# A change to a kernel

A Trainium2 kernel in Tile. Each change is traced through the code before it is run; then its result is given, and at the end why.

## The kernel

This version passes the check below. Parts that the changes do not touch are left out, as marked.

~~~python
import math
from contextlib import ExitStack
import concourse.bass as bass
import concourse.tile as tile
from concourse import mybir
# ... lines 6 to 11 stand in the diff
ALU = mybir.AluOpType
AX = mybir.AxisListType
PSUM = bass.MemoryType.PSUM
P = 128
PACK = 8
BITS = 4
MAXQ = 15
# ... lines 19 to 45 stand in the diff
    D = wo.shape[0]
    INTER = g_qw.shape[1]
    NTOK = B * S
    TB = 512
    NB = NTOK // TB
    TPB = TB // P
    KC = H // P
    FC = (INTER + P - 1) // P
    NCB = (INTER + CB - 1) // CB
    FPB = CB // P
    QT = S // P
    BPS = S // TB
# ... lines 58 to 74 stand in the diff
        w = min(CB, INTER - n * CB)
        for kc in range(KC):
# ... lines 77 to 83 stand in the diff
    bo_sb = const.tile([P, H], F32, tag="bo", name="bo_sb")
    bqk_sb = const.tile([P, 2], F32, tag="bqk", name="bqk_sb")
    bv_sb = const.tile([P, D], F32, tag="bv", name="bv_sb")
    def norm_t(blk):
        mv = small.tile([P, TPB, 2], F32, tag="mv", name=f"mv_{blk}")
        for i in range(TPB):
            st = small.tile([P, 6], F32, tag="st", name=f"st_{blk}_{i}")
            nc.vector.bn_stats(st, xt[blk * TPB + i])
            nc.vector.bn_aggr(mv[:, i, :], st)
        ve = small.tile([P, TPB], F32, tag="ve", name=f"ve_{blk}")
        nc.vector.tensor_scalar(ve, mv[:, :, 1], EPS, None, ALU.add)
        sd = small.tile([P, TPB], F32, tag="sd", name=f"sd_{blk}")
        nc.scalar.activation(sd, ve, AF.Sqrt)
        r0 = small.tile([P, TPB], F32, tag="r0", name=f"r0_{blk}")
        nc.vector.reciprocal(r0, sd)
        t = small.tile([P, TPB], F32, tag="t", name=f"t_{blk}")
        nc.vector.tensor_mul(t, r0, r0)
        nc.vector.tensor_mul(t, t, ve)
        nc.vector.tensor_scalar(t, t, -0.5, 1.5, ALU.mult, ALU.add)
        r = small.tile([P, TPB], F32, tag="r", name=f"r_{blk}")
        nc.vector.tensor_mul(r, r0, t)
        xnT = xnp.tile([P, KC, TB], F32, tag="xnT", name=f"xnT_{blk}")
        for i in range(TPB):
            xn = xnp.tile([P, H], F32, tag="xn", name=f"xn_{blk}_{i}")
            nc.vector.tensor_scalar(
                xn, xt[blk * TPB + i], mv[:, i, 0:1], r[:, i : i + 1], ALU.subtract, ALU.mult
            )
            pt = ps_tr.tile([P, KC, P], F32, tag="tr", name=f"pt_{blk}_{i}")
            for kc in range(KC):
                nc.tensor.transpose(pt[:, kc, :], xn[:, kc * P : (kc + 1) * P], ident)
            nc.vector.tensor_copy(xnT[:, :, i * P : (i + 1) * P], pt)
        return xnT
    def gate_up(blk, xnT, dq=None):
        for fc in range(FC):
            w = fw(fc)
            n, c = fc // FPB, (fc % FPB) * P
            gu = ps_mm.tile([P, 2 * TB], F32, tag="mm", name=f"gu_{blk}_{fc}")
            for half, wt in ((0, wg), (1, wu)):
                for kc in range(KC):
                    nc.tensor.matmul(
                        gu[:w, half * TB : (half + 1) * TB],
                        wt[kc, n][:, c : c + w],
                        xnT[:, kc, :],
                        start=(kc == 0),
                        stop=(kc == KC - 1),
                    )
                if dq is not None:
                    dq(fc, half)
            sg = xnp.tile([P, TB], F32, tag="sg", name=f"sg_{blk}_{fc}")
            nc.scalar.activation(sg[:w], gu[:w, 0:TB], AF.Silu)
            nc.vector.tensor_mul(hT[fc][:w], sg[:w], gu[:w, TB : 2 * TB])
    def down(blk, store):
        for i in range(TPB):
            t = blk * TPB + i
            po = ps_acc.tile([P, H], F32, tag="acc", name=f"po_{blk}_{i}")
            for fc in range(FC):
                w = fw(fc)
                nc.tensor.matmul(
                    po,
                    hT[fc][:w, i * P : (i + 1) * P],
                    wd[fc][:w],
                    start=(fc == 0),
                    stop=(fc == FC - 1),
                )
            nc.vector.scalar_tensor_tensor(xt[t], po, 0.5, xt[t], ALU.mult, ALU.add)
            if store:
                nc.sync.dma_start(of[t * P : (t + 1) * P, :], xt[t])
# ... lines 151 to 163 stand in the diff
            gno = prep.tile([NP, 1], I32, tag="gno", name="gno")
            gnf = prep.tile([NP, 1], F32, tag="gnf", name="gnf")
            ng = prep.tile([NP, 1], F32, tag="ng", name="ng")
            ng1 = prep.tile([NP, 1], F32, tag="ng1", name="ng1")
            nc.vector.memset(idx, 0)
            nc.vector.memset(qz, 0)
            nc.gpsimd.memset(s_all, 0.0)
            nc.gpsimd.memset(gno, -1)
            nc.gpsimd.memset(ng, float(NG["g"]))
            nc.gpsimd.memset(ng[64:NP], float(NG["d"]))
            for p0, sc, zz, ix in GW.values():
                G, K = sc.shape[0], ix.shape[0]
                nc.sync.dma_start(idx[p0 : p0 + G, :K], ix.partition_broadcast(G))
                nc.sync.dma_start(qz[p0 : p0 + G, : zz.shape[1]], zz)
                nc.sync.dma_start(s_all[p0 : p0 + G, : sc.shape[1]], sc)
                nc.gpsimd.iota(gno[p0 : p0 + G], pattern=[[0, 1]], base=0, channel_multiplier=1)
            nc.vector.tensor_copy(gnf, gno)
            nc.vector.tensor_scalar(ng1, ng, -1.0, None, ALU.add)
            nc.gpsimd.iota(sh, pattern=[[0, 1]], base=0, channel_multiplier=1)
            nc.vector.tensor_scalar(sh, sh, PACK - 1, 2, ALU.bitwise_and, ALU.logical_shift_left)
            nc.vector.tensor_scalar(neg, idx, 0.0, ng, ALU.is_lt, ALU.mult)
            nc.vector.tensor_tensor(oh, idx, neg, ALU.add)
            nc.vector.tensor_scalar(oh, oh, 0.0, ng1, ALU.max, ALU.min)
            nc.vector.tensor_scalar(oh, oh, gnf, None, ALU.is_equal)
            nc.vector.tensor_copy(ohb, oh)
            zi = idx.rearrange("g (c j) -> g c j", j=PACK)
            for j in range(PACK):
                nc.vector.tensor_scalar(
# ... lines 192 to 199 stand in the diff
            qw = qws[which]
            ncol = qw.shape[1]
# ... lines 202 to 215 stand in the diff
            ps = ps_tr.tile([P, CB], F32, tag="tr", name=f"ps_{nm}")
            pz = ps_acc.tile([P, CB], F32, tag="acc", name=f"pz_{nm}")
            krow = slice(kc * P, kc * P + rows)
            nc.tensor.matmul(
                pz[:rows, :w], ohb[p0 : p0 + G, krow], z_all[p0 : p0 + G, c0 : c0 + w], start=True, stop=True
            )
# ... lines 222 to 228 stand in the diff
            return [
                lambda which=which, kc=kc, wt=wt: dequant(which, kc, n * CB, wt[kc, n])
                for which, wt in (("g", wg), ("u", wu))
                for kc in range(KC)
            ]
# ... lines 234 to 241 stand in the diff
            for j, work in enumerate(todo):
                slot = (n - 1) * FPB * 2 + j * FPB * 2 // len(todo)
                slots.setdefault(slot, []).append(work)
        for fc in range(FC):
            slots.setdefault(2 * fc + 1, []).append(lambda fc=fc: dequant("d", fc, 0, wd[fc]))
        def dq_slot(fc, half):
            for work in slots.get(2 * fc + half, []):
                work()
        gate_up(0, xnT, dq_slot)
        nc.sync.dma_start(wqkv_sb, wqkv.rearrange("(kc p) f -> p kc f", p=P))
        nc.sync.dma_start(wo_sb, wo)
        nc.sync.dma_start(bo_sb, bo.partition_broadcast(P))
        nc.sync.dma_start(bv_sb, bqkv[2 * D : 3 * D].partition_broadcast(P))
        nc.sync.dma_start(bqk_sb, bqkv[0 : 2 * D].rearrange("(t p) -> p t", p=P))
    att_x = {}
    for blk in range(NB):
        if blk:
            gate_up(blk, xnT)
        if blk + 1 < NB:
            xnT = norm_t(blk + 1)
        else:
# ... lines 263 to 269 stand in the diff
            for j in range(BPS):
                xa = att_x[b0 + j]
                for nm, col, dst in (("q", 0, qT), ("k", 1, kT)):
                    pq = ps_acc.tile([P, TB], F32, tag="acc", name=f"p{nm}_{b}_{j}")
                    for kc in range(KC):
                        nc.tensor.matmul(
                            pq,
                            wqkv_sb[:, kc, col * D : (col + 1) * D],
                            xa[:, kc, :],
                            start=(kc == 0),
                            stop=(kc == KC - 1),
                        )
                    tt = att.tile([P, TB], F32, tag=f"{nm}{j}", name=f"{nm}T_{b}_{j}")
                    nc.vector.tensor_scalar(tt, pq, bqk_sb[:, col : col + 1], None, ALU.add)
                    dst.append(tt)
                pv = ps_acc.tile([P, TPB, D], F32, tag="acc", name=f"pv_{b}_{j}")
                for i in range(TPB):
                    for kc in range(KC):
                        nc.tensor.matmul(
                            pv[:, i, :],
                            xa[:, kc, i * P : (i + 1) * P],
                            wqkv_sb[:, kc, 2 * D : 3 * D],
                            start=(kc == 0),
                            stop=(kc == KC - 1),
# ... lines 294 to 298 left out
            def scores(i):
                sc = ps_mm.tile([P, S], F32, tag="mm", name=f"sc_{b}_{i}")
# ... lines 301 to 305 left out
                mx = small.tile([P, 1], F32, tag="mx", name=f"mx_{b}_{i}")
                nc.vector.tensor_reduce(mx, sc, AX.X, ALU.max)
                nmx = small.tile([P, 1], F32, tag="nmx", name=f"nmx_{b}_{i}")
                nc.vector.tensor_scalar(nmx, mx, -ISD, None, ALU.mult)
                pr = attp.tile([P, S], F32, tag="pr", name=f"pr_{b}_{i}")
                sm = small.tile([P, 1], F32, tag="sm", name=f"sm_{b}_{i}")
                nc.scalar.activation(pr, sc, AF.Exp, bias=nmx, scale=ISD, accum_out=sm)
                rs = small.tile([P, 1], F32, tag="rs", name=f"rs_{b}_{i}", bufs=QT)
                nc.vector.reciprocal(rs, sm)
                xi = xt[b * QT + i]
                nc.gpsimd.tensor_tensor(xi, xi, bo_sb, ALU.add)
                return pr, rs
            def probs_t(i, pr):
                c = (i % TPB) * P
                for g in range(QT // 4):
                    pt = ps_tr.tile([P, 4, P], F32, tag="tr", name=f"ppt_{b}_{i}_{g}")
                    for kk in range(4):
                        kt = 4 * g + kk
# ... lines 324 to 328 left out
            def attend(j, rss):
                po = ps_acc.tile([P, TB], F32, tag="acc", name=f"pav_{b}_{j}")
                for kt in range(QT):
                    nc.tensor.matmul(
# ... lines 333 to 336 left out
                        stop=(kt == QT - 1),
                    )
                oT = attp.tile([P, TB], F32, tag="oT", name=f"oT_{b}_{j}")
                nc.vector.tensor_copy(oT, po)
                for i in range(TPB):
                    t = b * QT + j * TPB + i
                    pw = ps_acc.tile([P, H], F32, tag="acc", name=f"pw_{b}_{j}_{i}")
                    nc.tensor.matmul(pw, oT[:, i * P : (i + 1) * P], wo_sb, start=True, stop=True)
                    nc.vector.scalar_tensor_tensor(xt[t], pw, rss[i], xt[t], ALU.mult, ALU.add)
            state = {}
            for i in range(QT + 1):
                if i < QT:
                    state[i] = scores(i)
                if i == 2:
                    if b + 1 < B:
                        for j in range(BPS):
                            att_x[b0 + BPS + j] = norm_t(b0 + BPS + j)
                    else:
                        xnT = norm_t(0)
                if i > 0:
                    probs_t(i - 1, state[i - 1][0])
                    if i % TPB == 0:
                        attend(i // TPB - 1, [state[m][1] for m in range(i - TPB, i)])
    for blk in range(NB):
        gate_up(blk, xnT)
# ... lines 362 to 367 stand in the diff
    "L0_ffn_up_qweight", "L0_ffn_up_scales", "L0_ffn_up_qzeros", "L0_ffn_up_g_idx",
    "L0_ffn_down_qweight", "L0_ffn_down_scales", "L0_ffn_down_qzeros", "L0_ffn_down_g_idx",
]
_OUTS = [((2, 1024, 512), "float32")]
def kernel(**inputs):
    import numpy as _np
    import concourse.bacc as _bacc
    import concourse.tile as _tile
    from concourse import mybir as _mybir
    from concourse.bass_utils import run_bass_kernel_spmd as _run
    nc = _bacc.Bacc("TRN2", target_bir_lowering=False, num_devices=1)
    arrays, args = {}, []
    for name in _INS:
        a = _np.ascontiguousarray(inputs[name])
        arrays[f"in_{name}_dram"] = a
        args.append(nc.dram_tensor(f"in_{name}_dram", a.shape, _mybir.dt.from_np(a.dtype), kind="ExternalInput").ap())
    for i, (shape, dtype) in enumerate(_OUTS):
        dt = _mybir.dt.from_np(_np.dtype(dtype))
        args.append(nc.dram_tensor(f"out_{i}_dram", shape, dt, kind="ExternalOutput").ap())
    with _tile.TileContext(nc) as tc:
        macaron_block(tc, *args)
# ... lines 389 to 391 left out
~~~

## The check

Each version is built for the chip and then run in the instruction-level simulator with its race detector on. The run must end, and the outputs must be finite and agree with the reference within bounds. A version can fail by a data race, a semaphore race, a deadlock, NaN or inf, wrong values, a read of memory that it has not written, or a refusal by the build. The simulator fills memory that was never written with NaN and refuses most reads of bytes that still belong to an earlier tile. Tile gives a tile its slot at its first write; tiles of one tag take their slots in the order in which the code first writes them, while other ready work may be reordered; a deadlock over slots is found when the kernel is built.

## Change 1, to the kernel above

~~~diff
--- before.py
+++ after.py
@@ -6,6 +6,7 @@
 from concourse.masks import make_identity
 from concourse._compat import with_exitstack
 F32 = mybir.dt.float32
+F16 = mybir.dt.float16
 BF16 = mybir.dt.bfloat16
 I32 = mybir.dt.int32
 AF = mybir.ActivationFunctionType
@@ -19,27 +20,9 @@
 EPS = 1e-5
 CB = 512
 @with_exitstack
-def macaron_block(
-    ctx: ExitStack,
-    tc: tile.TileContext,
-    x: bass.AP,
-    wqkv: bass.AP,
-    bqkv: bass.AP,
-    wo: bass.AP,
-    bo: bass.AP,
-    g_qw: bass.AP,
-    g_sc: bass.AP,
-    g_qz: bass.AP,
-    g_idx: bass.AP,
-    u_qw: bass.AP,
-    u_sc: bass.AP,
-    u_qz: bass.AP,
-    u_idx: bass.AP,
-    d_qw: bass.AP,
-    d_sc: bass.AP,
-    d_qz: bass.AP,
-    d_idx: bass.AP,
-    out: bass.AP,
+def general_block(
+    ctx: ExitStack, tc, x, wqkv, bqkv, wo, bo, g_qw, g_sc, g_qz, g_idx, u_qw, u_sc, u_qz, u_idx,
+    d_qw, d_sc, d_qz, d_idx, out, xt, ident,
 ):
     nc = tc.nc
     B, S, H = x.shape
@@ -58,17 +41,13 @@
     ISD = 1.0 / math.sqrt(D)
     def fw(fc):
         return min(P, INTER - fc * P)
-    xf = x.flatten_outer_dims()
     of = out.flatten_outer_dims()
-    const = ctx.enter_context(tc.tile_pool(name="const", bufs=1))
-    xnp = ctx.enter_context(tc.tile_pool(name="xnp", bufs=2))
-    small = ctx.enter_context(tc.tile_pool(name="small", bufs=4))
-    ps_mm = ctx.enter_context(tc.tile_pool(name="ps_mm", bufs=2, space=PSUM))
-    ps_acc = ctx.enter_context(tc.tile_pool(name="ps_acc", bufs=2, space=PSUM))
-    ps_tr = ctx.enter_context(tc.tile_pool(name="ps_tr", bufs=2, space=PSUM))
-    ident = const.tile([P, P], F32, tag="ident", name="ident")
-    make_identity(nc, ident)
-    xt = [const.tile([P, H], F32, tag=f"x{i}", name=f"x{i}") for i in range(NTOK // P)]
+    const = ctx.enter_context(tc.tile_pool(name="g_const", bufs=1))
+    xnp = ctx.enter_context(tc.tile_pool(name="g_xnp", bufs=2))
+    small = ctx.enter_context(tc.tile_pool(name="g_small", bufs=4))
+    ps_mm = ctx.enter_context(tc.tile_pool(name="g_ps_mm", bufs=2, space=PSUM))
+    ps_acc = ctx.enter_context(tc.tile_pool(name="g_ps_acc", bufs=2, space=PSUM))
+    ps_tr = ctx.enter_context(tc.tile_pool(name="g_ps_tr", bufs=2, space=PSUM))
     wg = {}
     wu = {}
     for n in range(NCB):
@@ -77,7 +56,9 @@
             wg[kc, n] = const.tile([P, w], F32, tag=f"wg{kc}_{n}", name=f"wg{kc}_{n}")
             wu[kc, n] = const.tile([P, w], F32, tag=f"wu{kc}_{n}", name=f"wu{kc}_{n}")
     wd = [const.tile([P, H], F32, tag=f"wd{fc}", name=f"wd{fc}") for fc in range(FC)]
-    hG = [const.tile([P, 4, TB], F32, tag=f"hG{g}", name=f"hG{g}") for g in range((FC + 3) // 4)]
+    hG = [
+        const.tile([P, min(4, FC - 4 * g), TB], F32, tag=f"hG{g}", name=f"hG{g}") for g in range((FC + 3) // 4)
+    ]
     hT = [hG[fc // 4][:, fc % 4, :] for fc in range(FC)]
     wqkv_sb = const.tile([P, KC, 3 * D], F32, tag="wqkv", name="wqkv_sb")
     wo_sb = const.tile([P, H], F32, tag="wo", name="wo_sb")
@@ -151,13 +132,13 @@
     GW = {"g": (0, g_sc, g_qz, g_idx), "u": (32, u_sc, u_qz, u_idx), "d": (64, d_sc, d_qz, d_idx)}
     NG = {k: v[1].shape[0] for k, v in GW.items()}
     NP = 64 + NG["d"]
-    with tc.tile_pool(name="dqc", bufs=1) as dqc, tc.tile_pool(name="dqp", bufs=2) as dqp:
+    with tc.tile_pool(name="g_dqc", bufs=1) as dqc, tc.tile_pool(name="g_dqp", bufs=2) as dqp:
         s_all = dqc.tile([NP, INTER], F32, tag="s_all", name="s_all")
         z_all = dqc.tile([NP, INTER], BF16, tag="z_all", name="z_all")
         oh = dqc.tile([NP, INTER], F32, tag="oh", name="oh")
         ohb = dqc.tile([NP, INTER], BF16, tag="ohb", name="ohb")
         sh = dqc.tile([P, 1], I32, tag="sh", name="sh")
-        with tc.tile_pool(name="prep", bufs=1) as prep:
+        with tc.tile_pool(name="g_prep", bufs=1) as prep:
             qz = prep.tile([NP, INTER // PACK], I32, tag="qz", name="qz")
             idx = prep.tile([NP, INTER], I32, tag="idx", name="idx")
             neg = prep.tile([NP, INTER], F32, tag="neg", name="neg")
@@ -192,8 +173,6 @@
                     zi[:, :, j], qz, BITS * j, MAXQ, ALU.logical_shift_right, ALU.bitwise_and
                 )
             nc.vector.tensor_scalar(z_all, idx, 1.0, None, ALU.add)
-        for i in range(TPB):
-            nc.sync.dma_start(xt[i], xf[i * P : (i + 1) * P, :])
         qws = {"g": g_qw, "u": u_qw, "d": d_qw}
         def dequant(which, kc, c0, dest):
             p0, G = GW[which][0], NG[which]
@@ -202,14 +181,14 @@
             rows = min(P, qw.shape[0] * PACK - kc * P)
             w = dest.shape[1]
             nm = f"{which}_{kc}_{c0}"
-            raw = dqp.tile([P, CB], I32, tag="raw", name=f"raw_{nm}", bufs=4)
+            raw = dqp.tile([P, CB], I32, tag="raw", name=f"raw_{nm}", bufs=2)
             src = bass.AP(
                 tensor=qw.tensor,
                 offset=qw.offset + kc * (P // PACK) * ncol + c0,
                 ap=[[ncol, rows // PACK], [0, PACK], [1, w]],
             )
             nc.sync.dma_start(raw[:rows, :w], src)
-            q = dqp.tile([P, CB], I32, tag="q", name=f"q_{nm}")
+            q = dqp.tile([P, CB], I32, tag="q", name=f"q_{nm}", bufs=1)
             nc.vector.tensor_scalar(
                 q[:rows, :w], raw[:rows, :w], sh[:rows], MAXQ, ALU.logical_shift_right, ALU.bitwise_and
             )
@@ -222,7 +201,7 @@
             nc.tensor.matmul(
                 ps[:rows, :w], oh[p0 : p0 + G, krow], s_all[p0 : p0 + G, c0 : c0 + w], start=True, stop=True
             )
-            qd = dqp.tile([P, CB], F32, tag="qd", name=f"qd_{nm}")
+            qd = dqp.tile([P, CB], F32, tag="qd", name=f"qd_{nm}", bufs=1)
             nc.vector.tensor_tensor(qd[:rows, :w], q[:rows, :w], pz[:rows, :w], ALU.subtract)
             nc.vector.tensor_tensor(dest[:rows], qd[:rows, :w], ps[:rows, :w], ALU.mult)
         def col_block(n):
@@ -234,8 +213,6 @@
         for work in col_block(0):
             work()
         xnT = norm_t(0)
-        for i in range(TPB, NTOK // P):
-            nc.sync.dma_start(xt[i], xf[i * P : (i + 1) * P, :])
         slots = {}
         for n in range(1, NCB):
             todo = col_block(n)
@@ -263,7 +240,7 @@
             for j in range(BPS):
                 att_x[j] = norm_t(j)
         down(blk, False)
-    with tc.tile_pool(name="att", bufs=1) as att, tc.tile_pool(name="attp", bufs=2) as attp:
+    with tc.tile_pool(name="g_att", bufs=1) as att, tc.tile_pool(name="g_attp", bufs=2) as attp:
         for b in range(B):
             b0 = b * BPS
             qT, kT, v = [], [], []
@@ -362,6 +339,528 @@
         if blk + 1 < NB:
             xnT = norm_t(blk + 1)
         down(blk, True)
+SMIN, SMAX = 2.0**-14, 2.0**-6
+XS = 2.0**10
+HS = 2.0
+QS = 2.0**4
+WS = 2.0**10
+OS = 2.0**-24
+LNP = 14 * math.log(2.0)
+class Fast:
+    def __init__(self, tc, ins, out):
+        self.tc, self.nc = tc, tc.nc
+        (self.x, self.wqkv, self.bqkv, self.wo, self.bo, self.g_qw, self.g_sc, self.g_qz, self.g_idx,
+         self.u_qw, self.u_sc, self.u_qz, self.u_idx, self.d_qw, self.d_sc, self.d_qz, self.d_idx) = ins
+        self.out = out
+        self.B, self.S, self.H = self.x.shape
+        self.D = self.wo.shape[0]
+        self.INTER = self.g_qw.shape[1]
+        self.NTOK = self.B * self.S
+        self.KC = self.H // P
+        self.FC = (self.INTER + P - 1) // P
+        self.GD = self.d_sc.shape[0]
+        self.NU = self.NTOK // 512
+        self.blocks = [(0, 256), (256, 512), (768, 512), (1280, self.INTER - 1280)]
+        self.n_act = 0
+    def fw(self, fc):
+        return min(P, self.INTER - fc * P)
+    def before(self, const, ctx):
+        nc, tc = self.nc, self.tc
+        KC, FC, H, INTER, GD = self.KC, self.FC, self.H, self.INTER, self.GD
+        FCP = FC * P
+        xf = self.x.flatten_outer_dims()
+        pre = ctx.enter_context(tc.tile_pool(name="pre", bufs=1))
+        pps = ctx.enter_context(tc.tile_pool(name="pre_ps", bufs=1, space=PSUM))
+        ga = pre.tile([P, 2, KC], I32, name="ga")
+        gd = pre.tile([32, INTER // 32], I32, name="gd")
+        sc = pre.tile([P, 3, INTER * KC // P], F32, name="sc")
+        nc.sync.dma_start(ga[:, 0, :], self.g_idx.rearrange("(p j) -> p j", p=P))
+        nc.sync.dma_start(ga[:, 1, :], self.u_idx.rearrange("(p j) -> p j", p=P))
+        nc.sync.dma_start(gd, self.d_idx.rearrange("(p j) -> p j", p=32))
+        nsc = INTER * KC // P
+        nsd = GD * H // P
+        nc.scalar.dma_start(sc[:, 0, :], self.g_sc.rearrange("g c -> (g c)").rearrange("(p j) -> p j", p=P))
+        nc.scalar.dma_start(sc[:, 1, :], self.u_sc.rearrange("g c -> (g c)").rearrange("(p j) -> p j", p=P))
+        nc.vector.memset(sc[:, 2, :], SMAX)
+        nc.scalar.dma_start(
+            sc[:, 2, 0:nsd], self.d_sc.rearrange("g c -> (g c)").rearrange("(p j) -> p j", p=P)
+        )
+        NP = 64 + GD
+        self.gw = {"g": (0, KC), "u": (32, KC), "d": (64, GD)}
+        s_all = pre.tile([64, FCP], F32, name="s_all")
+        qz = pre.tile([NP, INTER // PACK], I32, name="qz")
+        nc.gpsimd.memset(qz, 0)
+        nc.gpsimd.memset(s_all[:, INTER:FCP], 1.0)
+        for k, s, z in (("g", self.g_sc, self.g_qz), ("u", self.u_sc, self.u_qz), ("d", self.d_sc, self.d_qz)):
+            p0, G = self.gw[k]
+            if k != "d":
+                nc.sync.dma_start(s_all[p0 : p0 + G, :INTER], s)
+            nc.scalar.dma_start(qz[p0 : p0 + G, : z.shape[1]], z)
+        self.xp = [const.tile([P, 2, H], F32, tag=f"x{i}", name=f"x{i}") for i in range(self.NTOK // P // 2)]
+        for i in range(self.NTOK // P):
+            eng = nc.sync if i % 2 == 0 else nc.scalar
+            eng.dma_start(self.xp[i // 2][:, i % 2, :], xf[i * P : (i + 1) * P, :])
+        self.xt = [self.xp[i // 2][:, i % 2, :] for i in range(self.NTOK // P)]
+        self.ident = const.tile([P, P], F32, tag="ident", name="ident")
+        make_identity(nc, self.ident)
+        ea = pre.tile([P, 2, KC], I32, name="ea")
+        ed = pre.tile([32, INTER // 32], I32, name="ed")
+        nc.gpsimd.iota(ea, pattern=[[0, 2], [1, KC]], base=0, channel_multiplier=KC)
+        nc.gpsimd.iota(ed, pattern=[[1, INTER // 32]], base=0, channel_multiplier=INTER // 32)
+        nc.vector.tensor_scalar(ea, ea, 7, None, ALU.logical_shift_right)
+        nc.vector.tensor_scalar(ed, ed, 7, None, ALU.logical_shift_right)
+        bad = pre.tile([P, 4], F32, name="bad")
+        nea = pre.tile([P, 2, KC], F32, name="nea")
+        ned = pre.tile([32, INTER // 32], F32, name="ned")
+        nc.vector.memset(bad, 0.0)
+        nc.vector.tensor_tensor(nea, ga, ea, ALU.not_equal)
+        nc.vector.tensor_tensor(ned, gd, ed, ALU.not_equal)
+        nc.vector.tensor_reduce(bad[:, 0:1], nea, AX.XY, ALU.max)
+        nc.vector.tensor_reduce(bad[:32, 1:2], ned, AX.X, ALU.max)
+        sq = pre.tile([P, 3 * nsc], F32, name="sq")
+        scf = sc.rearrange("p a j -> p (a j)")
+        nc.vector.tensor_tensor(sq, scf, scf, ALU.mult)
+        lim = pre.tile([P, 2], F32, name="lim")
+        nc.vector.tensor_reduce(lim[:, 0:1], sq, AX.X, ALU.min)
+        nc.vector.tensor_reduce(lim[:, 1:2], sq, AX.X, ALU.max)
+        nc.vector.tensor_scalar(bad[:, 2:3], lim[:, 0:1], SMIN * SMIN, None, ALU.is_lt)
+        nc.vector.tensor_scalar(bad[:, 3:4], lim[:, 1:2], SMAX * SMAX, None, ALU.is_gt)
+        b1 = pre.tile([P, 1], F32, name="b1")
+        nc.vector.tensor_reduce(b1, bad, AX.X, ALU.max)
+        ones = pre.tile([P, 1], F32, name="ones")
+        nc.gpsimd.memset(ones, 1.0)
+        pf = pps.tile([1, 1], F32, name="pf")
+        nc.tensor.matmul(pf, b1, ones, start=True, stop=True)
+        self.flag = const.tile([1, 1], I32, tag="flag", name="flag")
+        nc.vector.tensor_copy(self.flag, pf)
+        self.sh = const.tile([P, 1], I32, tag="sh", name="sh")
+        nc.gpsimd.iota(self.sh, pattern=[[0, 1]], base=0, channel_multiplier=1)
+        nc.vector.tensor_scalar(self.sh, self.sh, PACK - 1, 2, ALU.bitwise_and, ALU.logical_shift_left)
+        self.z_all = const.tile([NP, INTER], BF16, tag="z_all", name="z_all")
+        zi = pre.tile([NP, INTER // PACK, PACK], I32, name="zi")
+        for j in range(PACK):
+            nc.vector.tensor_scalar(zi[:, :, j], qz, BITS * j, MAXQ, ALU.logical_shift_right, ALU.bitwise_and)
+        nc.vector.tensor_scalar(self.z_all, zi.rearrange("g c j -> g (c j)"), 1.0, None, ALU.add)
+        self.sel = const.tile([NP, GD, P], BF16, tag="sel", name="sel")
+        for p0, G in self.gw.values():
+            nc.scalar.copy(
+                self.sel[p0 : p0 + G, 0:G, :],
+                self.ident[p0 : p0 + G, p0 : p0 + G].unsqueeze(2).to_broadcast([G, G, P]),
+            )
+        pst = [pps.tile([P, FC, KC], F32, name=f"pst{h}") for h in range(2)]
+        for h, p0 in ((0, 0), (1, 32)):
+            for fc in range(FC):
+                nc.tensor.transpose(
+                    pst[h][:, fc, :],
+                    s_all[p0 : p0 + KC, fc * P : (fc + 1) * P],
+                    self.ident[p0 : p0 + KC, p0 : p0 + KC],
+                )
+        sT = pre.tile([P, 2, FC, KC], F32, name="sT")
+        for h in range(2):
+            nc.vector.tensor_copy(sT[:, h], pst[h])
+        self.rho = const.tile([P, 2, FC, KC - 1], F32, tag="rho", name="rho")
+        nc.vector.reciprocal(self.rho, sT[:, :, :, 1:KC])
+        nc.vector.tensor_tensor(self.rho, self.rho, sT[:, :, :, 0 : KC - 1], ALU.mult)
+        self.sF = const.tile([P, 2, FC], F32, tag="sF", name="sF")
+        nc.vector.tensor_scalar(self.sF[:, 0, :], sT[:, 0, :, KC - 1], 1.0 / XS, None, ALU.mult)
+        nc.vector.tensor_scalar(self.sF[:, 1, :], sT[:, 1, :, KC - 1], HS / XS, None, ALU.mult)
+    def norm_t(self, u, tag, xT):
+        nc = self.nc
+        mv = self.small.tile([P, 4, 2], F32, tag="mv", name=f"mv_{tag}")
+        for i in range(4):
+            st = self.small.tile([P, 6], F32, tag="st", name=f"st_{tag}_{i}")
+            nc.vector.bn_stats(st, self.xt[4 * u + i])
+            nc.vector.bn_aggr(mv[:, i, :], st)
+        ve = self.small.tile([P, 4], F32, tag="ve", name=f"ve_{tag}")
+        nc.vector.tensor_scalar(ve, mv[:, :, 1], EPS, None, ALU.add)
+        y = self.small.tile([P, 4], F32, tag="y", name=f"y_{tag}")
+        yi = self.small.tile([P, 4], I32, tag="yi", name=f"yi_{tag}")
+        t = self.small.tile([P, 4], F32, tag="t", name=f"t_{tag}")
+        nc.vector.tensor_scalar(yi, ve.bitcast(I32), 1, None, ALU.logical_shift_right)
+        nc.vector.tensor_scalar(y.bitcast(I32), yi, -1.0, float(0x5F3759DF), ALU.mult, ALU.add)
+        for n in range(3):
+            nc.vector.tensor_tensor(t, y, y, ALU.mult)
+            nc.vector.tensor_tensor(t, t, ve, ALU.mult)
+            nc.vector.tensor_scalar(t, t, -0.5, 1.5, ALU.mult, ALU.add)
+            nc.vector.scalar_tensor_tensor(y, y, XS if n == 2 else 1.0, t, ALU.mult, ALU.mult)
+        for i in range(4):
+            xn = self.ln.tile([P, self.H], F32, tag="xn", name=f"xn_{tag}_{i}")
+            nc.vector.tensor_scalar(
+                xn, self.xt[4 * u + i], mv[:, i, 0:1], y[:, i : i + 1], ALU.subtract, ALU.mult
+            )
+            hl = self.ln.tile([P, 2, self.H], F16, tag="hl", name=f"hl_{tag}_{i}")
+            nc.scalar.copy(hl[:, 0, :], xn)
+            nc.gpsimd.tensor_tensor(hl[:, 1, :], xn, hl[:, 0, :], ALU.subtract)
+            nc.sync.dma_start(
+                xT[:, :, i * P : (i + 1) * P], hl.rearrange("p a c -> p (a c)"), transpose=True
+            )
+    def dequant(self, parts, w, dest, pool):
+        nc = self.nc
+        nm = "_".join(f"{k}{kc}_{c0}" for k, kc, c0 in parts)
+        raw = pool.tile([P, 2, CB], I32, tag="raw", name=f"raw_{nm}", bufs=3)
+        q = pool.tile([P, 2, CB], I32, tag="q", name=f"q_{nm}", bufs=2)
+        pz = self.ps.tile([P, 2, CB], F32, tag="gu", name=f"pz_{nm}")
+        rows = P
+        for j, (k, kc, c0) in enumerate(parts):
+            p0, G = self.gw[k]
+            qw = {"g": self.g_qw, "u": self.u_qw, "d": self.d_qw}[k]
+            ncol = qw.shape[1]
+            rows = min(P, qw.shape[0] * PACK - kc * P)
+            src = bass.AP(
+                tensor=qw.tensor,
+                offset=qw.offset + kc * (P // PACK) * ncol + c0,
+                ap=[[ncol, rows // PACK], [0, PACK], [1, w]],
+            )
+            nc.sync.dma_start(raw[:rows, j, :w], src)
+            nc.tensor.matmul(
+                pz[:rows, j, :w],
+                self.sel[p0 : p0 + G, min(kc, G - 1), :rows],
+                self.z_all[p0 : p0 + G, c0 : c0 + w],
+                start=True,
+                stop=True,
+            )
+        n = len(parts)
+        nc.vector.tensor_scalar(
+            q[:rows, :n, :w], raw[:rows, :n, :w], self.sh[:rows], MAXQ,
+            ALU.logical_shift_right, ALU.bitwise_and,
+        )
+        nc.vector.tensor_tensor(dest[:rows], q[:rows, :n, :w], pz[:rows, :n, :w], ALU.subtract)
+    def after(self, ctx):
+        nc, tc = self.nc, self.tc
+        KC, FC, H, INTER, GD, D = self.KC, self.FC, self.H, self.INTER, self.GD, self.D
+        base = ctx.enter_context(tc.tile_pool(name="base", bufs=1))
+        self.small = ctx.enter_context(tc.tile_pool(name="small", bufs=2))
+        self.ln = ctx.enter_context(tc.tile_pool(name="ln", bufs=3))
+        self.wk = ctx.enter_context(tc.tile_pool(name="wk", bufs=3))
+        self.ps = ctx.enter_context(tc.tile_pool(name="ps", bufs=2, space=PSUM))
+        dram = ctx.enter_context(tc.tile_pool(name="dram", bufs=1, space=bass.MemoryType.DRAM))
+        self.xTp = ctx.enter_context(tc.tile_pool(name="xTp", bufs=4))
+        NU = self.NU
+        def new_xT(nm):
+            return self.xTp.tile([P, 2 * KC, 512], F16, tag="xT", name=f"xT_{nm}")
+        with tc.tile_pool(name="rdp", bufs=1) as rdp:
+            sa = rdp.tile([GD - 1, H], F32, name="sa")
+            sb = rdp.tile([GD - 1, H], F32, name="sb")
+            nc.scalar.dma_start(sa, self.d_sc[0 : GD - 1, :])
+            nc.scalar.dma_start(sb, self.d_sc[1:GD, :])
+            nc.vector.reciprocal(sb, sb)
+            nc.vector.tensor_tensor(sa, sa, sb, ALU.mult)
+            rd_d = dram.tile([GD - 1, H], F32, name="rd_d")
+            nc.scalar.dma_start(rd_d, sa)
+        self.rd = base.tile([P, GD - 1, H], F32, tag="rd", name="rd")
+        nc.scalar.dma_start(self.rd, rd_d.rearrange("g c -> (g c)").partition_broadcast(P))
+        self.sd9 = base.tile([P, H], F32, tag="sd9", name="sd9")
+        nc.scalar.dma_start(self.sd9, self.d_sc[GD - 1, :].partition_broadcast(P))
+        nc.vector.tensor_scalar(self.sd9, self.sd9, 0.5 / HS, None, ALU.mult)
+        self.iw = {}
+        for n, (c0, w) in enumerate(self.blocks):
+            for kc in range(KC):
+                self.iw[kc, n] = base.tile([P, 2, w], F16, tag=f"iw{kc}_{n}", name=f"iw{kc}_{n}")
+        self.iwd2 = [
+            base.tile([P, min(2, FC - f), H], F16, tag=f"iwd{f}", name=f"iwd{f}") for f in range(0, FC, 2)
+        ]
+        self.iwd = [self.iwd2[fc // 2][:, fc % 2, :] for fc in range(FC)]
+        with tc.tile_pool(name="dq", bufs=1) as dq, tc.tile_pool(name="ff1", bufs=1) as ff:
+            self.ff = ff
+            def dq_block(n):
+                c0, w = self.blocks[n]
+                for kc in range(KC):
+                    self.dequant([("g", kc, c0), ("u", kc, c0)], w, self.iw[kc, n], dq)
+            def dq_down(f):
+                self.dequant([("d", fc, 0) for fc in range(f, min(f + 2, FC))], H, self.iwd2[f // 2], dq)
+            xT = {}
+            xT[0] = new_xT("f0")
+            self.norm_t(0, "f0", xT[0])
+            dq_block(0)
+            def extra(fc):
+                if fc in (0, 3, 7):
+                    dq_block({0: 1, 3: 2, 7: 3}[fc])
+                if fc % 2 == 1 and fc + 1 < FC:
+                    dq_down(fc + 1)
+            dq_down(0)
+            for u in range(NU):
+                self.ffn(u, xT[u], "a", extra if u == 0 else None)
+                if u == 0:
+                    self.weights(base)
+                if u + 1 < NU and u + 1 not in xT:
+                    xT[u + 1] = new_xT(f"f{u + 1}")
+                    self.norm_t(u + 1, f"f{u + 1}", xT[u + 1])
+        with tc.tile_pool(name="att", bufs=2) as att:
+            self.att = att
+            for b in range(self.B):
+                xa = []
+                for j in range(2):
+                    t = new_xT(f"a{b}{j}")
+                    self.norm_t(2 * b + j, f"a{b}{j}", t)
+                    xa.append(t)
+                self.attention(b, xa)
+        with tc.tile_pool(name="ff2", bufs=1) as ff:
+            self.ff = ff
+            for u in range(NU):
+                t = new_xT(f"s{u}")
+                self.norm_t(u, f"s{u}", t)
+                self.ffn(u, t, "b", None)
+    def ffn(self, u, xT, ph, extra):
+        nc = self.nc
+        KC, FC, H, GD = self.KC, self.FC, self.H, self.GD
+        pd = []
+        for p in range(2):
+            pd.append(self.ps.tile([P, 2, H], F32, tag="d", name=f"pd_{ph}{u}_{p}"))
+        for fc in range(FC):
+            w = self.fw(fc)
+            n = next(i for i, (c0, cw) in enumerate(self.blocks) if c0 <= fc * P < c0 + cw)
+            c = fc * P - self.blocks[n][0]
+            nm = f"{ph}{u}_{fc}"
+            gu = self.ps.tile([P, 2, 512], F32, tag="gu", name=f"gu_{nm}")
+            for kc in range(KC):
+                for h in range(2):
+                    for part in range(2):
+                        nc.tensor.matmul(
+                            gu[:w, h, :],
+                            self.iw[kc, n][:, h, c : c + w],
+                            xT[:, part * KC + kc, :],
+                            start=(kc == 0 and part == 0),
+                            stop=(part == 1),
+                            skip_group_check=True,
+                        )
+                    if kc < KC - 1:
+                        r = self.rho[:w, h, fc, kc : kc + 1]
+                        if h == 0 or kc == 0:
+                            nc.scalar.mul(gu[:w, h, :], gu[:w, h, :], r)
+                        else:
+                            nc.vector.tensor_scalar(gu[:w, h, :], gu[:w, h, :], r, None, ALU.mult)
+            sg = self.ff.tile([P, 512], F32, tag="sg", name=f"sg_{nm}", bufs=2)
+            nc.scalar.activation(sg[:w], gu[:w, 0, :], AF.Silu, scale=self.sF[:w, 0, fc : fc + 1])
+            hf = self.ff.tile([P, 512], F32, tag="hf", name=f"hf_{nm}", bufs=2)
+            nc.vector.scalar_tensor_tensor(
+                hf[:w], gu[:w, 1, :], self.sF[:w, 1, fc : fc + 1], sg[:w], ALU.mult, ALU.mult
+            )
+            hh = self.ff.tile([P, 2, 512], F16, tag="hh", name=f"hh_{nm}", bufs=4)
+            nc.scalar.copy(hh[:w, 0, :], hf[:w])
+            nc.gpsimd.tensor_tensor(hh[:w, 1, :], hf[:w], hh[:w, 0, :], ALU.subtract)
+            for p in range(2):
+                for t in range(2):
+                    for part in range(2):
+                        nc.tensor.matmul(
+                            pd[p][:, t, :],
+                            hh[:w, part, (2 * p + t) * P : (2 * p + t + 1) * P],
+                            self.iwd[fc][:w],
+                            start=(fc == 0 and part == 0),
+                            stop=(part == 1),
+                            skip_group_check=True,
+                        )
+                if fc < GD - 1:
+                    nc.vector.tensor_tensor(
+                        pd[p], pd[p], self.rd[:, fc, :].unsqueeze(1).to_broadcast([P, 2, H]), ALU.mult
+                    )
+            if extra is not None:
+                extra(fc)
+        of = self.out.flatten_outer_dims()
+        for p in range(2):
+            y = self.wk.tile([P, 2, H], F32, tag="f4", name=f"y_{ph}{u}_{p}")
+            nc.vector.tensor_tensor(y, pd[p], self.sd9.unsqueeze(1).to_broadcast([P, 2, H]), ALU.mult)
+            xp = self.xp[2 * u + p]
+            nc.gpsimd.tensor_tensor(xp, xp, y, ALU.add)
+            if ph == "b":
+                r0 = (4 * u + 2 * p) * P
+                nc.sync.dma_start(of[r0 : r0 + 2 * P, :].rearrange("(t p) c -> p t c", p=P), xp)
+    def weights(self, base):
+        nc, tc = self.nc, self.tc
+        KC, H, D = self.KC, self.H, self.D
+        self.wq = base.tile([P, 2, KC, 3 * D], F16, tag="wq", name="wq")
+        self.woh = base.tile([P, 2, H], F16, tag="woh", name="woh")
+        self.bo_sb = base.tile([P, H], F32, tag="bo", name="bo_sb")
+        self.bqk = base.tile([P, 2], F32, tag="bqk", name="bqk")
+        self.bv = base.tile([P, D], F32, tag="bv", name="bv")
+        self.scl = base.tile([P, 1], F32, tag="scl", name="scl")
+        self.gam = base.tile([P, 1], F32, tag="gam", name="gam")
+        nc.sync.dma_start(self.bo_sb, self.bo.partition_broadcast(P))
+        nc.sync.dma_start(self.bv, self.bqkv[2 * D : 3 * D].partition_broadcast(P))
+        nc.sync.dma_start(self.bqk, self.bqkv[0 : 2 * D].rearrange("(t p) -> p t", p=P))
+        with tc.tile_pool(name="wp", bufs=1) as wp:
+            w32 = wp.tile([P, KC, 3 * D], F32, name="w32")
+            wo32 = wp.tile([P, H], F32, name="wo32")
+            nc.sync.dma_start(w32, self.wqkv.rearrange("(kc p) f -> p kc f", p=P))
+            nc.sync.dma_start(wo32, self.wo)
+            b3 = wp.tile([P, 3], F32, name="b3")
+            nc.sync.dma_start(b3, self.bqkv.rearrange("(t p) -> p t", p=P))
+            wf = w32.rearrange("p k f -> p (k f)")
+            mm = wp.tile([P, 6], F32, name="mm")
+            nc.vector.tensor_reduce(mm[:, 0:1], wf, AX.X, ALU.max)
+            nc.vector.tensor_reduce(mm[:, 1:2], wf, AX.X, ALU.min)
+            nc.vector.tensor_reduce(mm[:, 2:3], b3, AX.X, ALU.max)
+            nc.vector.tensor_reduce(mm[:, 3:4], b3, AX.X, ALU.min)
+            nc.vector.tensor_scalar(mm[:, 2:4], mm[:, 2:4], 1.0 / 512, None, ALU.mult)
+            nc.vector.tensor_reduce(mm[:, 4:5], wo32, AX.X, ALU.max)
+            nc.vector.tensor_reduce(mm[:, 5:6], wo32, AX.X, ALU.min)
+            mn = wp.tile([P, 6], F32, name="mn")
+            nc.vector.tensor_scalar(mn, mm, -1.0, None, ALU.mult)
+            nc.vector.tensor_tensor(mm, mm, mn, ALU.max)
+            m2 = wp.tile([P, 2], F32, name="m2")
+            nc.vector.tensor_reduce(m2[:, 0:1], mm[:, 0:4], AX.X, ALU.max)
+            nc.vector.tensor_reduce(m2[:, 1:2], mm[:, 4:6], AX.X, ALU.max)
+            pm = self.ps.tile([P, 2, 512], F32, tag="d", name="pm")
+            nc.tensor.transpose(pm[:2, 0, 0:P], m2, self.ident)
+            m1 = wp.tile([2, 1], F32, name="m1")
+            nc.vector.tensor_reduce(m1, pm[:2, 0, 0:P], AX.X, ALU.max)
+            nc.vector.tensor_scalar(m1, m1, 2.0**-40, 2.0**40, ALU.max, ALU.min)
+            pw = wp.tile([2, 2], F32, name="pw")
+            nc.vector.tensor_scalar(
+                pw[:, 0:1].bitcast(I32), m1.bitcast(I32), 0x7F800000, None, ALU.bitwise_and
+            )
+            nc.vector.tensor_scalar(
+                pw[:, 1:2].bitcast(I32), pw[:, 0:1].bitcast(I32), -1.0, float(0x7F000000), ALU.mult, ALU.add
+            )
+            dg = wp.tile([2, 2, 2], F32, name="dg")
+            for j in range(2):
+                nc.vector.tensor_scalar(dg[:, j, :], self.ident[:2, :2], pw[:, j : j + 1], None, ALU.mult)
+            on2 = wp.tile([2, P], F32, name="on2")
+            nc.vector.memset(on2, 1.0)
+            nc.tensor.matmul(pm[:, 1, 0:4], on2, dg.rearrange("p a b -> p (a b)"), start=True, stop=True)
+            ms = wp.tile([P, 4], F32, name="ms")
+            nc.vector.tensor_copy(ms, pm[:, 1, 0:4])
+            inv = wp.tile([P, 2], F32, name="inv")
+            nc.vector.tensor_scalar(inv, ms[:, 2:4], WS, None, ALU.mult)
+            wqf = self.wq.rearrange("p a k f -> p a (k f)")
+            nc.scalar.mul(wqf[:, 0, :], wf, inv[:, 0:1])
+            nc.vector.scalar_tensor_tensor(
+                wqf[:, 1, :], wf, inv[:, 0:1], wqf[:, 0, :], ALU.mult, ALU.subtract
+            )
+            nc.scalar.mul(self.woh[:, 0, :], wo32, inv[:, 1:2])
+            nc.vector.scalar_tensor_tensor(
+                self.woh[:, 1, :], wo32, inv[:, 1:2], self.woh[:, 0, :], ALU.mult, ALU.subtract
+            )
+            nc.vector.tensor_scalar(self.bqk, self.bqk, ms[:, 2:3], QS, ALU.mult, ALU.mult)
+            nc.vector.tensor_scalar(self.bv, self.bv, ms[:, 2:3], QS, ALU.mult, ALU.mult)
+            nc.vector.tensor_tensor(self.scl, ms[:, 0:1], ms[:, 0:1], ALU.mult)
+            nc.vector.tensor_scalar(self.scl, self.scl, 1.0 / math.sqrt(D) / QS / QS, None, ALU.mult)
+            nc.vector.tensor_tensor(self.gam, ms[:, 0:1], ms[:, 1:2], ALU.mult)
+            nc.vector.tensor_scalar(self.gam, self.gam, 1.0 / (QS * OS * WS), None, ALU.mult)
+    PARTS = ((0, 0), (0, 1), (1, 0))
+    def attention(self, b, xa):
+        nc = self.nc
+        KC, H, D, S = self.KC, self.H, self.D, self.S
+        QT = S // P
+        sq = QS / (XS * WS)
+        qk = self.xTp.tile([P, 2, 2, S], F16, tag="xT", name=f"qk_{b}")
+        vv = self.xTp.tile([P, 2, QT, D], F16, tag="xT", name=f"vv_{b}")
+        for c in range(2):
+            pq = self.ps.tile([P, 2, 512], F32, tag="d", name=f"pq_{b}_{c}")
+            for kc in range(KC):
+                for a, m in self.PARTS:
+                    for h in range(2):
+                        nc.tensor.matmul(
+                            pq[:, h, :],
+                            self.wq[:, a, kc, c * D : (c + 1) * D],
+                            xa[h][:, m * KC + kc, :],
+                            start=(kc == 0 and a == 0 and m == 0),
+                            stop=(kc == KC - 1 and a == 1),
+                            skip_group_check=True,
+                        )
+            t = self.wk.tile([P, S], F32, tag="f4", name=f"tq_{b}_{c}")
+            nc.vector.tensor_scalar(
+                t, pq.rearrange("p h t -> p (h t)"), sq, self.bqk[:, c : c + 1], ALU.mult, ALU.add
+            )
+            nc.scalar.copy(qk[:, c, 0, :], t)
+            nc.gpsimd.tensor_tensor(qk[:, c, 1, :], t, qk[:, c, 0, :], ALU.subtract)
+        pv = self.ps.tile([P, QT, D], F32, tag="d", name=f"pv_{b}")
+        for i in range(QT):
+            for kc in range(KC):
+                for a, m in self.PARTS:
+                    nc.tensor.matmul(
+                        pv[:, i, :],
+                        xa[i // 4][:, a * KC + kc, (i % 4) * P : (i % 4 + 1) * P],
+                        self.wq[:, m, kc, 2 * D : 3 * D],
+                        start=(kc == 0 and a == 0 and m == 0),
+                        stop=(kc == KC - 1 and a == 1),
+                    )
+        t = self.wk.tile([P, QT, D], F32, tag="f4", name=f"tv_{b}")
+        nc.vector.scalar_tensor_tensor(
+            t, pv, sq, self.bv.unsqueeze(1).to_broadcast([P, QT, D]), ALU.mult, ALU.add
+        )
+        nc.scalar.copy(vv[:, 0], t)
+        nc.gpsimd.tensor_tensor(vv[:, 1], t, vv[:, 0], ALU.subtract)
+        rss = {}
+        pT = {}
+        for i in range(QT):
+            j, c = i // 4, (i % 4) * P
+            if c == 0:
+                pT[j] = self.att.tile([P, 2 * QT, 512], F16, tag="pT", name=f"pT_{b}_{j}")
+            sc = self.ps.tile([P, 2, 512], F32, tag="gu", name=f"sc_{b}_{i}")
+            for a, m in self.PARTS:
+                for h in range(2):
+                    nc.tensor.matmul(
+                        sc[:, h, :],
+                        qk[:, 0, a, i * P : (i + 1) * P],
+                        qk[:, 1, m, h * 512 : (h + 1) * 512],
+                        start=(a == 0 and m == 0),
+                        stop=(a == 1),
+                        skip_group_check=True,
+                    )
+            scf = sc.rearrange("p h t -> p (h t)")
+            mx = self.small.tile([P, 1], F32, tag="mx", name=f"mx_{b}_{i}")
+            nc.vector.tensor_reduce(mx, scf, AX.X, ALU.max)
+            nmx = self.small.tile([P, 1], F32, tag="nmx", name=f"nmx_{b}_{i}")
+            nc.vector.tensor_scalar(nmx, mx, self.scl, -1.0, ALU.mult, ALU.mult)
+            nc.vector.tensor_scalar(nmx, nmx, LNP, None, ALU.add)
+            pr = self.wk.tile([P, S], F32, tag="f4", name=f"pr_{b}_{i}")
+            sm = self.small.tile([P, 1], F32, tag="sm", name=f"sm_{b}_{i}")
+            nc.scalar.activation(pr, scf, AF.Exp, bias=nmx, scale=self.scl, accum_out=sm)
+            rs = self.small.tile([P, 1], F32, tag="rs", name=f"rs_{b}_{i}", bufs=QT)
+            nc.vector.reciprocal(rs, sm)
+            nc.vector.tensor_scalar(rs, rs, self.gam, None, ALU.mult)
+            rss[i] = rs
+            ph = self.att.tile([P, 2, S], F16, tag="ph", name=f"ph_{b}_{i}", bufs=3)
+            nc.scalar.copy(ph[:, 0, :], pr)
+            nc.gpsimd.tensor_tensor(ph[:, 1, :], pr, ph[:, 0, :], ALU.subtract)
+            nc.sync.dma_start(pT[j][:, :, c : c + P], ph.rearrange("p a s -> p (a s)"), transpose=True)
+            xi = self.xt[b * QT + i]
+            nc.gpsimd.tensor_tensor(xi, xi, self.bo_sb, ALU.add)
+        for j in range(2):
+            po = self.ps.tile([P, 2, 512], F32, tag="d", name=f"po_{b}_{j}")
+            for kt in range(QT):
+                for a, m in self.PARTS:
+                    nc.tensor.matmul(
+                        po[:, 0, :],
+                        vv[:, a, kt, :],
+                        pT[j][:, m * QT + kt, :],
+                        start=(kt == 0 and a == 0 and m == 0),
+                        stop=(kt == QT - 1 and a == 1),
+                        skip_group_check=True,
+                    )
+            oh = self.att.tile([P, 2, 512], F16, tag="oh", name=f"oh_{b}_{j}")
+            nc.scalar.activation(oh[:, 0, :], po[:, 0, :], AF.Copy, scale=OS)
+            nc.vector.scalar_tensor_tensor(
+                oh[:, 1, :], po[:, 0, :], OS, oh[:, 0, :], ALU.mult, ALU.subtract
+            )
+            for p in range(2):
+                pw = self.ps.tile([P, 2, 512], F32, tag="d", name=f"pw_{b}_{j}_{p}")
+                for t in range(2):
+                    i = 2 * p + t
+                    for a, m in self.PARTS:
+                        nc.tensor.matmul(
+                            pw[:, t, :],
+                            oh[:, a, i * P : (i + 1) * P],
+                            self.woh[:, m, :],
+                            start=(a == 0 and m == 0),
+                            stop=(a == 1),
+                            skip_group_check=True,
+                        )
+                    xi = self.xt[b * QT + 4 * j + i]
+                    nc.vector.scalar_tensor_tensor(xi, pw[:, t, :], rss[4 * j + i], xi, ALU.mult, ALU.add)
+def macaron_block(tc, *args):
+    nc = tc.nc
+    ins, out = args[:-1], args[-1]
+    with tc.tile_pool(name="const", bufs=1) as const:
+        fast = Fast(tc, ins, out)
+        with ExitStack() as ctx:
+            fast.before(const, ctx)
+        bad = nc.values_load(fast.flag, min_val=0, max_val=P)
+        with tc.If(bad == 0) as cmp:
+            with ExitStack() as ctx:
+                fast.after(ctx)
+        with cmp.Else():
+            general_block(tc, *args, fast.xt, fast.ident)
 _INS = [
     "L0_attn_x", "L0_attn_Wqkv", "L0_attn_bqkv", "L0_attn_Wo", "L0_attn_bo",
     "L0_ffn_gate_qweight", "L0_ffn_gate_scales", "L0_ffn_gate_qzeros", "L0_ffn_gate_g_idx",
~~~

### Trace

1. Hunks in order.
- `F16` is added.
- `macaron_block` becomes `general_block` and receives `xt` and `ident`; its pools get a `g_` prefix.
- `hG` is trimmed to `min(4, FC - 4 * g)`.
- Both `xt` load loops are removed.
- `raw`, `q`, `qd` drop to 2, 1, 1 slots.
- `Fast.before` loads x, computes `flag`, `z_all`, `sel`, `rho`, `sF`.
- `Fast.after`, `ffn`, `weights`, `attention` use PSUM tags `gu` and `d`, fp16 high/low pairs and transposing DMAs.
- The new `macaron_block` branches on `flag`.

2. Shapes. The output gives B=2, S=1024, H=512, KC=4, QT=8. INTER and GD are not printed. The blocks and the name `sd9` fit INTER=1376, FC=11, GD=10, NP=74; these are assumed below. The input values are not printed either, so both branches are traced.

3. Removed loads. Who writes `xt` now? `eng.dma_start(self.xp[i // 2][:, i % 2, :], ...)` covers all 16 tiles before the branch, and `make_identity(nc, self.ident)` writes `ident`. In the general branch `q` and `qd` are each read within the same `dequant` call before the next is written, so one slot serialises without a cycle. `hT[10]` is `hG[2][:, 2, :]`, inside the 3 kept.

4. Unwritten reads in `before`. Rows 4 to 31 of `s_all` are never loaded below INTER. The transposes read only `s_all[p0 : p0 + KC, ...]`, rows 0–3 and 32–35, and columns 1376–1407 hold the memset 1.0. `sc[:, 2, 40:43]` holds `SMAX`. `bad[32:, 1]` comes from `memset(bad, 0.0)`. `qz` is zeroed first. `sel` is read at `[p0 : p0 + G, min(kc, G - 1), :rows]`, within the copied region.

5. Weights ready before use? Block 0 serves fc 0–1. Block 1 is made after fc 0 and first needed at fc 2; block 2 after fc 3, needed at 6; block 3 after fc 7, needed at 10. `dq_down(0)` covers 0–1, and fc 1, 3, 5, 7, 9 make 2, 4, 6, 8, 10. For f=10 rows is 96 and `self.iwd[fc][:w]` reads 96. `self.weights(base)` runs before any attention.

6. PSUM space. `gu` is 2 banks × 2 slots and `d` the same (`pv` is 4096 B): 8 banks. `pre_ps` is closed before the branch. The general branch keeps 4+2+2.

7. Accumulation with rescaling in between. `nc.scalar.mul(gu[:w, h, :], gu[:w, h, :], r)` sits between matmuls of one group. The Trainium skill, "PSUM — Partial Sum Buffer", states that ScalarE and VectorE writes leave the written-bits alone, and that the stop flag has no effect on them. It warns that a nonzero seed is overwritten where bits are clear. Here `start=(kc == 0 and part == 0)` writes all 512 columns of that bank, so later matmuls add. Halves h=0 and h=1 are separate banks, so one start does not clear the other. The same holds for `pd[p][:, t, :]`, `pq`, `sc`, `pw`. In `pv` four groups share a bank but each finishes before the next starts.

8. Row tiles. In `dequant`, "g" (partition 0) writes `pz[:, 0]` and "u" (partition 32) writes `pz[:, 1]`, different banks. `pst[0]` and `pst[1]` are separate tiles. If they shared one slot, the copy of `pst[0]` depends on nothing in `pst[1]`, so no cycle forms.

9. Slots. Tag `d`: `pd[0]`, `pd[1]` fill both during `ffn`; `dequant` draws on `gu`, and `pm` follows the release by the `y` multiplies. In attention `po` is finished by the two `oh` writes before the second `pw` needs its slot. Tag `xT` (4): a00, a01, `qk`, `vv` fill all four in write order; a10 waits for a00, freed after `pv`. `pT` has two live of 2, `rs` eight live of `bufs=QT`. No tile waits on a later one.

10. SBUF, attention phase, in bytes, small tiles taken at 32.
- const: 32768+512+32+32+2752+2560+288+96 = 39040.
- base: 18432+2048+22016+11264+6144+2048+2048+32+512+64 = 64608.
- small 832, ln 12288, wk 12288, xTp 32768.
- Subtotal 161824; att 32768+12288+4096 = 49152.
The total is 210976 against about 212992, leaving some 2000 B. The first FFN phase adds 20480+16384+about 9000, near 207700. The general branch peaks during `g_prep`: 39040+99872+24576+1500+16544+8192+11900, near 201600. All fit.

11. Operand legality. GpSimd touches only SBUF (`hl`, `hh`, `xp`, `qk`, `vv`, `ph`). Each VectorE instruction has at most one PSUM tensor input, and its PSUM writes are fp32. The Trainium skill, "DMA: Bandwidth & Descriptors", requires a transposing DMA to come from SP or ACT, be 2-byte, land in SBUF and not overlap a second transposing stream. All are `nc.sync`, fp16, at offsets of 256 B multiples. On a 3-D destination such as `xT[:, :, i * P : (i + 1) * P]`, and on `values_load`, the Trainium skill does not say; the reads `part * KC + kc` and `m * QT + kt` match 128-column chunks in order.

12. Arithmetic. Gate/up: ((A0·s0/s1+A1)·s1/s2+A2)·s2/s3+A3, times `sF` = s3/XS (s3·`HS`/XS for up), is the scaled sum (for up, `HS` times it). Down: `fc < GD - 1` rescales through fc 8; fc 9 and 10 share s9, matching the clamp `ng1` of the general path; `0.5 / HS` undoes `HS`. `ms` is [p_qkv, p_o, 1/p_qkv, 1/p_o], since 0x7F000000 minus a power-of-two pattern is its reciprocal and is exact in fp32. `pw` = sm·(o·wo)·QS·OS·WS/(p_qkv·p_o), cancelled by `gam` and `1/sm`. `LNP` scales `pr` and `sm` alike.

13. fp16 range. |xn| ≤ √512·1024 ≈ 23200, `pr` ≤ 2^14, `wq` < 2048, all under 65504. Reciprocals of scales are finite where `flag` is 0, since |s| ≥ 2^-14, and the padding is 1.0. Three Newton steps bring the inverse root to fp32 accuracy, and the dropped low×low term is about 2^-22 relative.

14. DRAM hop. `rd_d` is a pool tile, written from `sa` and then read with a broadcast; Tile tracks both accesses and places the wait. `xi += bo_sb` is ordered after the `norm_t` reads of the same tile.

15. Weighing. No printed line gives a certain fault. The residual risks, in order met, are a build refusal (the 2 KiB SBUF margin, the 3-D transposing DMA, the branch machinery), then precision. The riskiest new access is the in-place rescale of `gu` and `pd` mid-group, closed by `start=(kc == 0 and part == 0)` and `start=(fc == 0 and part == 0)` on separate banks. The forecast is a pass, with moderate confidence.

Verdict before the run: it passes the check (chance of passing: 56 in 100).

### Result

The version passed the check.

## Why change 1 passed

A near version failed with a data race:

~~~text
PsumBankConflict: PSUM bank conflict (core 0): PE WRITE(pst_159) and the earlier PE WRITE(pst_159) both use PSUM bank 1, partitions 0-31, and nothing orders them: the earlier instruction is PE instruction #11 and engine PE is only synchronized with PE instructions through #0. PSUM collision: two Tensor Engine matmuls from different row tiles (stationary operands at SBUF partitions 0 and 32, tiling mode 32x128) write the same PSUM bank quadrant (partitions 0-127 and 0-127) without ordering. The PE array runs different row tiles of one tiling mode concurrently; on trn2 this is NRT error 1004 (PSUM_COLLISION) at 4 or more fp32 columns per matmul and silently wrong sums at 1-2 columns.
[cut]
~~~

From that version to this one:

~~~diff
--- before.py
+++ after.py
@@ -448,14 +448,15 @@
                 self.ident[p0 : p0 + G, p0 : p0 + G].unsqueeze(2).to_broadcast([G, G, P]),
             )
-        pst = pps.tile([P, 2, FC, KC], F32, name="pst")
+        pst = [pps.tile([P, FC, KC], F32, name=f"pst{h}") for h in range(2)]
         for h, p0 in ((0, 0), (1, 32)):
             for fc in range(FC):
                 nc.tensor.transpose(
-                    pst[:, h, fc, :],
+                    pst[h][:, fc, :],
                     s_all[p0 : p0 + KC, fc * P : (fc + 1) * P],
                     self.ident[p0 : p0 + KC, p0 : p0 + KC],
                 )
         sT = pre.tile([P, 2, FC, KC], F32, name="sT")
-        nc.vector.tensor_copy(sT, pst)
+        for h in range(2):
+            nc.vector.tensor_copy(sT[:, h], pst[h])
         self.rho = const.tile([P, 2, FC, KC - 1], F32, tag="rho", name="rho")
         nc.vector.reciprocal(self.rho, sT[:, :, :, 1:KC])
~~~

The most fragile place is the transposition of the scales in `Fast.before`. Gate scales are read from `s_all[p0 : p0 + KC, ...]` at partition 0 and up scales at partition 32, so the two series of transposes come from different row tiles. The Trainium skill, "PSUM — Partial Sum Buffer", states the deciding rule: different row tiles must not write one bank and quadrant at the same time, and software has to keep them apart. The message agrees, including error 1004 from 4 fp32 columns; each transpose here writes KC = 4.

In the near version `pst` was one tile `[P, 2, FC, KC]`, 352 B per partition at the assumed FC = 11, so both series wrote one bank with only queue order between them. The message names bank 1 and operands at partitions 0 and 32. PE instruction #11 is likely the last `h = 0` transpose, met by the first of `h = 1`.

The line `pst = [pps.tile([P, FC, KC], F32, name=f"pst{h}") for h in range(2)]` closes it: Tile pads each PSUM tile to a bank, and two live tiles do not share one. `dequant` is safe the same way, since `pz[:rows, j, :w]` puts partitions 0 and 32 in different 2 KiB banks. A chip run is not run.

The trace in hindsight. Step 8 decided it: `pst[0]` and `pst[1]` are separate tiles, though step 15 ranked the mid-group rescale as the riskiest access instead. The sums of step 10 recount correctly (39040, 64608, 161824, 210976, margin about 1,900 B). The result settles the build doubts of steps 10, 11 and 15: the space fits, and the 3-D transposing DMA and `values_load` are accepted. It does not show which branch ran, and the rescale of step 7 on a chip is not run. Step 2 guessed INTER = 1376 and GD = 10; steps 3, 4, 5, 10 and 12 rest on that. Step 10 puts the general branch's peak in `g_prep`, but it did not sum the attention phase, which is partly left out. The printed tiles there (`q0` to `k1` 8192, `pr` 8192, `oT` 4096) bring the about 165000 held outside the dequant pools to about 185500. The values add 4096 and the transposed probabilities go into `hG`, already counted, so this phase is near 189600, below the near 201600 of `g_prep`.

To carry over. When a change adds matmuls or transposes whose operands start at different SBUF partitions (here 0 and 32), check that each series writes its own PSUM tile or bank. Small outputs packed into one tile share a bank, and queue order does not separate row tiles of one tiling mode.
